# A change to a kernel

A Trainium2 kernel in raw Bass. Each change is traced through the code before it is run; then its result is given, and at the end why.

## The inputs

From the reference program:

~~~python
kernel_name = 'mk_perceiver_d1_seqx_r4_c825d0'
~~~

The reference program's inputs, by name, type and shape:

~~~text
x: float32 [32, 32, 1024]
ctx_4096: float32 [32, 257, 1024]
L0_xattn_Wq: float32 [1024, 1024]
L0_xattn_Wk: float32 [1024, 256]
L0_xattn_Wv: float32 [1024, 256]
L0_xattn_Wo: float32 [1024, 1024]
L0_attn_eta: float32 [1]
L0_ffn_gate_w: float32 [1024, 8]
L0_ffn_expert_w: float32 [8, 1024, 1024]
~~~

## The kernel

This version passes the check below. Parts that the changes do not touch are left out, as marked.

~~~python
from contextlib import ExitStack
import concourse.bass as bass
from concourse import mybir
ALU = mybir.AluOpType
ACT = mybir.ActivationFunctionType
AXX = mybir.AxisListType.X
F32 = mybir.dt.float32
F32R = mybir.dt.float32r
U32 = mybir.dt.uint32
I32 = mybir.dt.int32
P = 128
B = 32
SQ = 32
SK = 257
D = 1024
KC = D // P
# ... lines 17 to 19 left out
NT = B * SQ // P
# ... lines 21 to 23 left out
E = 8
SKP = SK + 1
PASSES = ((0, 0), (0, 1), (1, 0))
SLOT = KC * D
SLOT_BYTES = 4 * SLOT
HIGH0, HIGH1, LOW0, LOW1, STAGE = (i * SLOT_BYTES for i in range(5))
class Shared:
    def __init__(self, nc, ctx):
        sb = lambda *a: ctx.enter_context(nc.sbuf_tensor(*a))
        sem = lambda n: ctx.enter_context(nc.semaphore(n))
        self.ident = sb("ident", [P, P], F32)
        base = nc.sbuf_base
        sb("shared_map", [P, 4 * SLOT + 4 * D], F32)
        self.at = lambda name, offset, shape, dtype=F32: nc.alloc_sbuf_tensor_at(name, shape, dtype, offset=base + offset)
        self.wkv = [self.at("wkv_" + part, HIGH1 + i * SLOT_BYTES // 2, [P, KC, 2 * KV], F32R) for i, part in enumerate("hl")]
        self.cx = self.at("cx", STAGE, [P, 2, 2, D])
        self.oT = self.at("oT", HIGH0, [P, KC, B * SQ])
        self.wo = [self.at("wo_h", HIGH1, [P, KC, D], F32R), self.at("wo_l", LOW1, [P, KC, D], F32R)]
        self.w = [self.at("w_h", HIGH0, [P, 2 * SLOT], F32R), self.at("w_l", LOW0, [P, 2 * SLOT], F32R)]
        self.tiles = sb("tiles", [1, 7, COLS], I32)
        self.banks = [ctx.enter_context(nc.psum_tensor(f"bank{i}", [P, 512], F32)) for i in range(8)]
        self.chunk_loaded = [sem(f"chunk_loaded{c}") for c in range(KC)]
        self.q_stored = [sem("q_stored0"), sem("q_stored1")]
        self.cl_loaded, self.cx_loaded = sem("cl_loaded"), [sem("cx_loaded0"), sem("cx_loaded1")]
        self.w_h_ready, self.w_l_ready = sem("w_h_ready"), sem("w_l_ready")
        self.idx = sb("idx", [P, 2, 2], I32)
        self.xg = self.at("xg", STAGE, [P, 2, D])
        self.idx_loaded, self.xg_loaded = sem("idx_loaded"), sem("xg_loaded")
def pipelined(eng, n, step, head=1, tail=1):
    assert head % 2 == 1
    pairs = (n - head - tail) // 2
    for t in range(head):
        step(t, t % 2)
    with eng.Fori(0, pairs) as i:
        step(2 * i + head, head % 2)
        step(2 * i + head + 1, (head + 1) % 2)
    for t in range(head + 2 * pairs, n):
        step(t, t % 2)
def wait_apart(eng, sem, value, passed):
    eng.wait_ge(sem, value)
    if not known(value):
        eng.sem_inc(passed, 1)
def known(t):
    return isinstance(t, int)
class Norm:
# ... lines 69 to 79 left out
    def on_vector(self, dve, t, out, src):
# ... lines 81 to 85 left out
        return dve.tensor_scalar(out, src, self.mean_var[:, 0:1], self.rstd[:, 0:1], ALU.subtract, ALU.mult)
# ... lines 87 to 94 left out
WKV_SPLIT = {NT - 3: range(KC // 2), NT - 2: range(KC // 2, KC)}
def queries(nc, sh, x, wq, wk, wv, context, q_dram, cl):
    with ExitStack() as ctx:
        sb = lambda *a: ctx.enter_context(nc.sbuf_tensor(*a))
        sem = lambda n: ctx.enter_context(nc.semaphore(n))
        ident, banks, wkv, cx, chunk_loaded, cx_loaded = sh.ident, sh.banks, sh.wkv, sh.cx, sh.chunk_loaded, sh.cx_loaded
        q_stored = sh.q_stored
        wkv_raw = sh.at("wkv_raw", STAGE, [P, KC, 2 * KV])
        wq_raw = sh.at("wq_raw", HIGH0, [P, KC, D])
        wq_s = [sh.at("wq_h", LOW0, [P, KC, D], F32R), sh.at("wq_l", LOW1, [P, KC, D], F32R)]
        x_in = sb("x_in", [P, 2, D], F32)
        xn = sb("xn", [P, 2, D], F32)
        xT = [sb("xT_h", [P, 2, D], F32R), sb("xT_l", [P, 2, D], F32R)]
        q_sb = sb("q_sb", [P, 2, D], F32)
        qT = [sb("qT_h", [P, 2, D], F32R), sb("qT_l", [P, 2, D], F32R)]
# ... lines 110 to 124 left out
        def _(sp):
# ... lines 126 to 128 left out
            for c in range(KC):
                sp.dma_start(wq_raw[:, c, :], wq[c * P:(c + 1) * P, :]).then_inc(chunk_loaded[c], 16)
# ... lines 131 to 134 left out
            def step(t, par):
                if not known(t) or t + 2 < NT:
                    sp.wait_ge(xn_ready, t + 1)
                    load_x(t + 2, par)
            pipelined(sp, NT, step, tail=3)
            sp.dma_start(cl[:, :], context[:, 2 * P, :]).then_inc(sh.cl_loaded, 16)
# ... lines 141 to 144 left out
        def _(pool):
# ... lines 146 to 150 left out
            pipelined(pool, NT, lambda t, par: norm.on_gpsimd(pool, t))
        @block.scalar
        def _(act):
            def xT_high(t, par):
                if not known(t) or t >= 2:
                    act.wait_ge(q_done, 2 * t - 2)
                for h in range(2):
                    act.wait_ge(xT_done, 2 * t + h + 1)
                    act.activation(xT[0][:, par, h * 512:(h + 1) * 512], xT_ps[h][:, :], ACT.Copy).then_inc(xT_h_ready, 1)
            xT_high(0, 0)
            for c in range(KC):
                act.wait_ge(chunk_loaded[c], 16)
                act.activation(wq_s[0][:, c, :], wq_raw[:, c, :], ACT.Copy).then_inc(wq_h_ready, 1)
            def step(t, par):
                if not known(t) or t + 1 < NT:
                    xT_high(t + 1, 1 - par)
                if known(t) and t in WKV_SPLIT:
                    for n in range(2):
                        act.wait_ge(wkv_loaded[n], 16)
                    for c in WKV_SPLIT[t]:
                        act.activation(wkv[0][:, c, :], wkv_raw[:, c, :], ACT.Copy).then_inc(wkv_h_ready, 1)
                for h in range(2):
# ... lines 173 to 175 left out
                    act.activation(q_sb[:, par, h * 512:(h + 1) * 512], q_ps[par][h][:, :], ACT.Copy).then_inc(q_copied, 1)
# ... lines 177 to 180 left out
            def store_q(t, par):
                act.wait_ge(qT_l_ready, t + 1)
                for part in range(2):
                    act.dma_start(q_dram[part, bass.ds(t, 1)].rearrange("a p n -> p (a n)"),
                                  qT[part][:, par, :].bitcast(F32)).then_inc(q_stored[par], 16)
            def qT_high(t, par):
                if not known(t) or t >= 2:
                    act.wait_ge(q_stored[par], (t - par) * 16)
                for h in range(2):
                    act.wait_ge(qT_done, 2 * t + h + 1)
                    o = act.activation(by_batch(qT[0][:, par, :])[:, 4 * h:4 * h + 4],
                                       qT_ps[h][:, :].rearrange("p (m b q) -> p m b q", m=4, q=SQ), ACT.Copy, scale=SCALE)
                    if h == 1:
                        o.then_inc(qT_h_ready, 1)
            pipelined(act, NT, step, head=3, tail=3)
# ... lines 196 to 199 left out
        def _(dve):
# ... lines 201 to 205 left out
            def xT_low(t, par):
                for h in range(2):
                    dve.wait_ge(xT_h_ready, 2 * t + h + 1)
                    dve.tensor_tensor(xT[1][:, par, h * 512:(h + 1) * 512], xT_ps[h][:, :],
                                      xT[0][:, par, h * 512:(h + 1) * 512].bitcast(F32), ALU.subtract).then_inc(xT_l_ready, 1)
            def qT_low(t, par):
# ... lines 212 to 214 left out
                for h in range(2):
                    for m in range(4):
                        o = dve.scalar_tensor_tensor(out=by_batch(qT[1][:, par, :])[:, 4 * h + m],
                                                     in0=qT_ps[h][:, m * P:(m + 1) * P].rearrange("p (b q) -> p b q", q=SQ),
                                                     scalar=SCALE, in1=by_batch(qT[0][:, par, :])[:, 4 * h + m].bitcast(F32),
                                                     op0=ALU.mult, op1=ALU.subtract)
# ... lines 221 to 224 left out
            for c in range(KC):
                dve.wait_ge(wq_h_ready, c + 1)
                dve.tensor_tensor(wq_s[1][:, c, :], wq_raw[:, c, :], wq_s[0][:, c, :].bitcast(F32), ALU.subtract).then_inc(wq_ready, 1)
            def step(t, par):
                if not known(t) or t + 1 < NT:
                    xT_low(t + 1, 1 - par)
                if not known(t) or t + 2 < NT:
                    normalize(t + 2, par)
                if known(t) and t in WKV_SPLIT:
                    for c in WKV_SPLIT[t]:
                        dve.wait_ge(wkv_h_ready, c + 1)
                        dve.tensor_tensor(wkv[1][:, c, :], wkv_raw[:, c, :], wkv[0][:, c, :].bitcast(F32),
                                          ALU.subtract).then_inc(wkv_l_ready, 1)
                if not known(t) or t >= 1:
                    qT_low(t - 1, 1 - par)
            pipelined(dve, NT, step, head=3, tail=3)
            qT_low(7, 1)
        @block.tensor
        def _(pe):
# ... lines 244 to 261 left out
            def step(t, par):
# ... lines 263 to 265 left out
                for k in range(KC):
                    if known(t) and t == 0:
                        pe.wait_ge(wq_ready, k + 1)
                    if k == 4 and (not known(t) or t + 1 < NT):
# ... lines 270 to 279 left out
            pipelined(pe, NT, step, head=3)
# ... lines 281 to 283 left out
def context_rows(context, b):
    return context[bass.ds(b, 1), 0:2 * P, :].rearrange("o (p a) n -> p (o a n)", a=2)
def slot_head(s):
    return s // 4, s % 4
def cat_index(s):
    j, g = slot_head(s)
    return 2 * g + j
def slot_cols(s):
    j, g = slot_head(s)
    return slice((4 * j + g) * DH, (4 * j + g + 1) * DH)
def over_batches(eng, step):
    pipelined(eng, B + 2, step, head=3, tail=5)
class Stages:
    def __init__(self, b):
        self.project = not known(b) or b < B
        self.next = not known(b) or b + 1 < B
        self.heads = not known(b) or 1 <= b <= B
        self.rest = not known(b) or b >= 2
# ... lines 302 to 309 stand in the diff
    with ExitStack() as ctx:
        sb = lambda *a: ctx.enter_context(nc.sbuf_tensor(*a))
        sem = lambda n: ctx.enter_context(nc.semaphore(n))
        ident, banks, wkv, cx, oT, wo_s, chunk_loaded, cx_loaded = (
            sh.ident, sh.banks, sh.wkv, sh.cx, sh.oT, sh.wo, sh.chunk_loaded, sh.cx_loaded)
        half = SLOT_BYTES // 2
        cT = [sh.at("cT_" + part, LOW0 + i * half, [P, 2, KC, 2 * P], F32R) for i, part in enumerate("hl")]
        kT = [sh.at("kT_" + part, LOW1 + i * half, [P, 2, 2, SKP], F32R) for i, part in enumerate("hl")]
        clT = [sh.at("clT_" + part, LOW1 + i * half + 16 * SKP, [P, KC, P], F32R) for i, part in enumerate("hl")]
        zeros = sh.at("zeros", LOW1 + 16 * SKP + 4 * KC * P, [P, 512])
        vl_sb = sh.at("vl_sb", LOW1 + half + 16 * SKP + 4 * KC * P, [B, KV])
        kl = [sh.at("kl_" + part, LOW1 + i * half + 16 * SKP + 4 * KC * P + 4 * 512, [P, 2, B], F32R) for i, part in enumerate("hl")]
        assert 16 * SKP + 4 * KC * P + 4 * 512 + 8 * B <= half
        wo_raw = [sh.at("wo_raw0", STAGE, [P, KC // 2, D]), sh.at("wo_raw1", LOW0, [P, KC // 2, D])]
        wo_loaded = lambda c: wo_raw[c // (KC // 2)][:, c % (KC // 2), :]
        kcat = sb("kcat", [P, 2, 4 * 2, SKP], F32R)
        qcat = sb("qcat", [P, 2, NG, REP * SQ], F32R)
        v_sb = sb("v_sb", [P, 2, 2, KV], F32)
# ... lines 328 to 360 left out
        def queries_stored(eng):
            for par in range(2):
                eng.wait_ge(sh.q_stored[par], 32 * NT // 2)
        block = ctx.enter_context(nc.Block())
        @block.sync
        def _(sp):
# ... lines 367 to 372 left out
            def step(b, par):
# ... lines 374 to 385 left out
                for part, ready in enumerate((kT_h_ready, kT_l_ready)):
                    if part == 0:
                        wait_apart(sp, klast_ready, 2 * b + 2, passed)
                    sp.wait_ge(ready, b + 1)
                    sp.dma_start(k_dram[part, par], kT[part][:, par, :, :].rearrange("p j n -> p (j n)").bitcast(F32)).then_inc(k_stored[part], 16)
                for part in range(2):
                    sp.wait_ge(k_stored[part], 16 * b + 16)
                    for c in (part, part + 2):
                        sp.dma_start(kcat[c * DH:(c + 1) * DH, par, :, :].rearrange("d (g j) n -> d g (j n)", g=4).bitcast(F32),
                                     k_dram[part, par].rearrange("(g d) n -> d g n", g=4)).then_inc(kcat_loaded[par], 16)
# ... lines 396 to 399 left out
            def load_wo(c):
                sp.dma_start(wo_loaded(c), wo[c * P:(c + 1) * P, :]).then_inc(chunk_loaded[c], 16)
            over_batches(sp, step)
        @block.gpsimd
        def _(pool):
            pool.memset(zeros[:, :], 0.0).then_inc(zeros_ready, 1)
            for part in range(2):
                pool.memset(clT[part][:, :, :].bitcast(F32), 0.0).then_inc(pads_ready, 1)
                pool.memset(kT[part][:, :, :, SK:SKP].bitcast(F32), 0.0).then_inc(pads_ready, 1)
# ... lines 409 to 411 left out
            def q_of_batch(b, part):
                return q_dram[part, bass.ds(b // BT, 1), :, bass.ds((b % BT) * NG * SQ, NG * SQ)].rearrange("o (g d) n -> d (o g) n", g=4)
            def step(b, par):
                st = Stages(b)
                if st.project:
# ... lines 417 to 419 left out
                    for part in range(2):
                        pool.tensor_copy(kT[part][:, par, :, SK - 1:SK], kl[part][:, :, bass.ds(b, 1)].bitcast(F32)).then_inc(klast_ready, 1)
# ... lines 422 to 434 left out
        def _(act):
            def context_high(b, par, m):
# ... lines 437 to 439 left out
                act.activation(cT[0][:, par, 2 * m:2 * m + 2, :].rearrange("p a n -> p (a n)"), cT_ps[m % 2][:, :], ACT.Copy).then_inc(cT_h_ready, 1)
            def copy_v(b, par):
# ... lines 442 to 444 left out
                act.activation(v_sb[:, par, :, :].rearrange("p a n -> p (a n)"), v_ps[:, :], ACT.Copy).then_inc(v_copied, 1)
            def split_wo(c):
                act.wait_ge(v_done, B)
                act.wait_ge(chunk_loaded[c], 32)
                act.activation(wo_s[0][:, c, :], wo_loaded(c), ACT.Copy).then_inc(wo_h_ready, 1)
            act.wait_ge(pads_ready, 4)
            act.wait_ge(clT_done, 1)
            act.activation(clT[0][:, :, 0:B], cT_ps[0][:, 0:KC * B].rearrange("p (k b) -> p k b", b=B), ACT.Copy).then_inc(clT_h_ready, 1)
            act.wait_ge(kvl_done, 2)
            act.activation(kl[0][:, :, :].rearrange("p j b -> p (j b)"), k_ps[:, 0:2 * B], ACT.Copy).then_inc(kl_h_ready, 1)
            act.activation(vl_sb[:, :], v_ps[0:B, 0:KV], ACT.Copy).then_inc(vl_copied, 1)
# ... lines 456 to 458 left out
            def step(b, par):
                st = Stages(b)
                for s in range(NG):
# ... lines 462 to 465 left out
                    if s == 3 and st.project:
# ... lines 467 to 469 left out
                        act.activation(kT[0][:, par, :, 0:2 * P], k_ps[:, :].rearrange("p (j n) -> p j n", j=2), ACT.Copy).then_inc(kT_h_ready, 1)
# ... lines 471 to 473 left out
                    if s == 1 and st.rest:
                        act.wait_ge(last_turned, b - 1)
                        act.activation(plT[:, :], v_ps[0:NG, 0:P], ACT.Copy).then_inc(last_copied, 1)
                    if s == 4 and st.rest:
                        act.wait_ge(o_done, b - 1)
                        act.activation(oT[:, :, bass.ds((b - 2) * SQ, SQ)],
                                       o_ps[:, 0:2 * P].rearrange("p (m q) -> p m q", q=SQ), ACT.Copy).then_inc(o_copied, 1)
# ... lines 481 to 488 left out
        def _(dve):
            def context_low(b, par, m):
                dve.wait_ge(cT_h_ready, 4 * b + m + 1)
                high = cT[0][:, par, 2 * m:2 * m + 2, :].rearrange("p a n -> p (a n)").bitcast(F32)
                dve.tensor_tensor(cT[1][:, par, 2 * m:2 * m + 2, :].rearrange("p a n -> p (a n)"), cT_ps[m % 2][:, :],
                                  high, ALU.subtract).then_inc(cT_l_ready, 1)
            dve.wait_ge(clT_h_ready, 1)
            dve.tensor_tensor(clT[1][:, :, 0:B], cT_ps[0][:, 0:KC * B].rearrange("p (k b) -> p k b", b=B),
                              clT[0][:, :, 0:B].bitcast(F32), ALU.subtract).then_inc(clT_l_ready, 1)
            dve.wait_ge(kl_h_ready, 1)
            dve.tensor_tensor(kl[1][:, :, :].rearrange("p j b -> p (j b)"), k_ps[:, 0:2 * B],
                              kl[0][:, :, :].rearrange("p j b -> p (j b)").bitcast(F32), ALU.subtract).then_inc(kl_l_ready, 1)
# ... lines 501 to 503 left out
            def normalize(a, ap, i):
# ... lines 505 to 507 left out
                dve.tensor_scalar(prob[:, ap, i, 0:SK], prob[:, ap, i, 0:SK], rsums[:, i:i + 1], None, ALU.mult).then_inc(prob_ready, 1)
            def step(b, par):
                st = Stages(b)
                for s in range(NG):
# ... lines 512 to 521 left out
                    if s == 3 and st.project:
# ... lines 523 to 525 left out
                        dve.tensor_tensor(kT[1][:, par, :, 0:2 * P], k_ps[:, :].rearrange("p (j n) -> p j n", j=2),
                                          kT[0][:, par, :, 0:2 * P].bitcast(F32), ALU.subtract).then_inc(kT_l_ready, 1)
                    if s % 2 == 1 and st.next:
                        context_low(b + 1, 1 - par, s // 2)
                    for c in wo_chunks(b, s):
                        if c == 0:
                            for part in range(2):
                                dve.wait_ge(k_stored[part], 16 * B)
                        dve.wait_ge(wo_h_ready, c + 1)
                        dve.tensor_tensor(wo_s[1][:, c, :], wo_loaded(c), wo_s[0][:, c, :].bitcast(F32), ALU.subtract).then_inc(wo_l_ready, 1)
            over_batches(dve, step)
        @block.tensor
        def _(pe):
# ... lines 539 to 593 left out
            pe.wait_ge(sh.cl_loaded, 16)
# ... lines 595 to 644 left out
                    if s == 7 and st.next:
                        pe.wait_ge(cT_l_ready, 4 * b + 6)
                        pe.wait_ge(kT_l_ready, b + 1)
                    project(b, par, s, True)
                    if s >= 2 and st.heads:
                        turn_prob(b - 1, 1 - par, s - 2)
                    if s % 2 == 0 and st.next:
                        transpose_context(b + 1, 1 - par, s // 2)
                    if s == 0 and st.project:
                        pe.wait_ge(cT_l_ready, 4 * b + 4)
                    project(b, par, s, False)
                    if s == 6 and st.heads:
                        times_values(b - 1, 1 - par, 0)
                    if s == 2 and st.rest:
                        times_values(b - 2, par, 1)
            over_batches(pe, step)
MT = 2 * NT + E - 1
# ... lines 662 to 675 stand in the diff
        yT = sb("yT", [P, D], F32)
        x3 = sb("x3", [P, 2, D], F32)
        n = sb("n", [P, 2, D], F32)
        x3z = n
        nT = sb("nT", [P, D], F32)
        gate_sb = sb("gate_sb", [P, KC, E], F32)
        eta_sb = sb("eta_sb", [P, 1], F32)
        low = sb("low", [P, 1], F32)
        prob = sb("prob2", [P, SQ], F32)
        psum_row = sb("psum_row", [P, 1], F32)
        scale = sb("scale", [P, 2, 1], F32)
        probT = sb("probT", [P, P], F32)
        logits = sb("logits", [P, E], F32)
        top = sb("top", [P, E], F32)
        top_i = sb("top_i", [P, E], U32)
        gap = sb("gap", [P, 1], F32)
        egap = sb("egap", [P, 1], F32)
# ... lines 693 to 695 left out
        before = sb("before", [P, E], F32)
        ranked = sb("ranked", [P, E], F32)
        row = sb("row", [P, 2, E], F32)
        slot = sb("slot", [P, 2 * NT], I32)
# ... lines 700 to 703 left out
        entries = sb("entries", [P, 4 * NT], I32)
        no_tokens = sb("no_tokens", [P, 2 * ROWS // P], I32)
        counts = sb("counts", [P, E], F32)
        steps128 = sb("steps128", [P, E, NT], F32)
        over = sb("over", [P, E, NT], F32)
# ... lines 709 to 716 left out
        e_f = sb("e_f", [1, 2, COLS], F32)
        f_f = sb("f_f", [1, 2, COLS], F32)
# ... lines 719 to 721 left out
        o_ps, t_ps, r_ps, g_ps, e_ps = banks[0:2], banks[2:4], banks[4:6], banks[6], banks[7]
        x_loaded = [sem("x2_loaded0"), sem("x2_loaded1")]
        small_loaded, slots_cleared = sem("small_loaded"), sem("slots_cleared")
        consts = sem("consts")
        ot_h_ready, ot_l_ready, xo_done, x2_ready, y_ready = sem("ot_h_ready"), sem("ot_l_ready"), sem("xo_done"), sem("x2_ready"), sem("y_ready")
        t_done, t_copied, g_done, low_ready, prob_ready, probT_ready = (
            sem("t_done"), sem("t_copied"), sem("g_done"), sem("low_ready"), sem("prob_ready"), sem("probT_ready"))
        psr_ready, scale_ready, r_done, z_ready, x3_ready, n_ready = (
            sem("psr_ready"), sem("scale_ready"), sem("r_done"), sem("z_ready"), sem("x3_ready"), sem("n_ready"))
        x3_stored = [sem("x3_stored0"), sem("x3_stored1")]
        gate_done, logits_ready, route, gap_ready, egap_ready, both_ready, rank_done, rows_ready = (
            sem("gate_done"), sem("logits_ready"), sem("route"), sem("gap_ready"), sem("egap_ready"), sem("both_ready"),
            sem("rank_done"), sem("rows_ready"))
        scattered, counted, plan, passed = sem("scattered"), sem("counted"), sem("plan"), sem("passed2")
        N_STEPS = NT + 3
        def steps(eng, step):
            pipelined(eng, N_STEPS, step, head=3, tail=4)
# ... lines 739 to 744 stand in the diff
            return 2 * t - 3
        @block.sync
        def _(sp):
            def load_x(t, par):
                sp.dma_start(x_in[:, par, :], x[bass.ts(t, P), :]).then_inc(x_loaded[par], 16)
            load_x(0, 0)
            load_x(1, 1)
            sp.dma_start(gate_sb[:, :, :], gate.rearrange("(c p) e -> p c e", p=P)).then_inc(small_loaded, 16)
            sp.dma_start(eta_sb[:, :], eta.rearrange("(a b) -> a b", a=1).to_broadcast([P, 1])).then_inc(small_loaded, 16)
            sp.wait_ge(consts, 10)
            sp.dma_start(slot_dram.rearrange("(p n) o -> p (n o)", p=P), no_tokens[:, :]).then_inc(slots_cleared, 16)
            def step(t, par):
# ... lines 757 to 765 stand in the diff
                    sp.dma_start(out[bass.ds((t - 2) * P, P), :], x3[:, par, :]).then_inc(x3_stored[par], 16)
            steps(sp, step)
            for par in range(2):
                sp.wait_ge(x3_stored[par], 32 * NT // 2)
        @block.gpsimd
        def _(pool):
            pool.memset(probT[:, :], 0.0).then_inc(consts, 1)
            pool.memset(ones[:, :], 1.0).then_inc(consts, 1)
            pool.memset(before[:, :], 0.0).then_inc(consts, 1)
            pool.iota(no_tokens[:, :], [[1, 2 * ROWS // P]], base=B * SQ, channel_multiplier=2 * ROWS // P).then_inc(consts, 1)
            pool.memset(zero8[:, :], 0.0).then_inc(consts, 1)
            pool.iota(expert_iota[:, :], [[1, E]], base=0, channel_multiplier=0, allow_small_or_imprecise_dtypes=True).then_inc(consts, 1)
            pool.iota(region[:, :], [[B * SQ, E]], base=0, channel_multiplier=0, allow_small_or_imprecise_dtypes=True).then_inc(consts, 1)
            pool.iota(entries[:, :].rearrange("p (t k c) -> p t k c", k=2, c=2)[:, :, :, 0], [[P, NT], [0, 2]], base=0,
                      channel_multiplier=1).then_inc(consts, 1)
            pool.iota(steps128[:, :, :], [[0, E], [P, NT]], base=0, channel_multiplier=0, allow_small_or_imprecise_dtypes=True).then_inc(consts, 1)
            pool.iota(tile_iota[:, :], [[1, COLS]], base=0, channel_multiplier=0, allow_small_or_imprecise_dtypes=True).then_inc(consts, 1)
            pool.wait_ge(consts, 10)
            pool.affine_select(out=earlier[:, :], in_=ones[:, :], compare_op=ALU.is_gt, fill=0.0, base=0,
# ... lines 785 to 804 left out
            def slot_of(t, c):
                return slot[:, bass.ds(2 * t + c, 1)]
# ... lines 807 to 810 left out
            pool.wait_ge(scattered, 16 * 2 * NT)
            pool.dma_start(sh.idx[:, 0, :], slot_dram[0:P, :]).then_inc(sh.idx_loaded, 16)
            pool.wait_ge(x2_ready, 2 * NT)
            for par in range(2):
                pool.wait_ge(x3_stored[par], 32 * NT // 2)
            pool.wait_ge(sh.idx_loaded, 16)
            pool.indirect_dma_start(sh.xg[:, 0, :], None, n_dram, bass.IndirectOffsetOnAxis(ap=sh.idx[:, 0, 0:1], axis=0),
                                    bounds_check=B * SQ - 1, oob_is_err=False).then_inc(sh.xg_loaded, 16)
        @block.scalar
        def _(act):
            def ot_high(t, par):
                if not known(t) or t >= 2:
                    act.wait_ge(xo_done, 2 * t - 2)
                act.activation(ot[0][:, par, :, :], oT[:, :, bass.ds(t * P, P)], ACT.Copy).then_inc(ot_h_ready, 1)
            ot_high(0, 0)
            def copy_turned(dst, number):
                for h in range(2):
                    act.wait_ge(t_done, 2 * number + h + 1)
                    act.activation(dst[:, h * 512:(h + 1) * 512], t_ps[h][:, :], ACT.Copy).then_inc(t_copied, 1)
            def step(t, par):
                if on(t, -1) and on(t, 0):
                    ot_high(t + 1, 1 - par)
                if on(t, 1):
                    if not known(t) or t >= 2:
                        act.wait_ge(g_done, t - 1)
                    copy_turned(yT, turned_before(t))
                if on(t, 2):
                    if not known(t) or t >= 3:
                        act.wait_ge(gate_done, t - 2)
                    copy_turned(nT, turned_before(t) + (1 if on(t, 1) else 0))
                if on(t, 3):
                    act.wait_ge(gap_ready, t - 2)
                    act.activation(egap[:, :], gap[:, :], ACT.Exp).then_inc(egap_ready, 1)
                if on(t, 1):
# ... lines 845 to 854 stand in the diff
            def ot_low(t, par):
                dve.wait_ge(ot_h_ready, t + 1)
                dve.tensor_tensor(ot[1][:, par, :, :], oT[:, :, bass.ds(t * P, P)], ot[0][:, par, :, :].bitcast(F32), ALU.subtract).then_inc(ot_l_ready, 1)
            ot_low(0, 0)
            dve.wait_ge(consts, 11)
            dve.wait_ge(small_loaded, 32)
            def step(t, par):
                if on(t, 1):
                    dve.wait_ge(x_loaded[1 - par], (t - 2 + par) * 8 + 16)
                    if not known(t) or t >= 3:
                        dve.wait_ge(x3_ready, 2 * (t - 3) + 2)
                    for h in range(2):
                        dve.wait_ge(xo_done, 2 * (t - 1) + h + 1)
                        dve.tensor_tensor(x2[:, 1 - par, h * 512:(h + 1) * 512], o_ps[h][:, :], x_in[:, 1 - par, h * 512:(h + 1) * 512], ALU.add).then_inc(x2_ready, 1)
                    dve.wait_ge(x2_ready, 2 * t)
                    norm2.on_vector(dve, t - 1, y[:, 1 - par, :], x2[:, 1 - par, :]).then_inc(y_ready, 1)
                if on(t, 2):
                    if not known(t) or t >= 4:
                        dve.wait_ge(x3_stored[par], (t - 2 - par) * 16)
                    wait_apart(dve, scale_ready, t - 1, passed)
                    for h in range(2):
                        dve.wait_ge(r_done, 2 * (t - 2) + h + 1)
                        dve.scalar_tensor_tensor(out=x3z[:, par, h * 512:(h + 1) * 512], in0=r_ps[h][:, :], scalar=scale[:, par, :],
                                                 in1=y[:, par, h * 512:(h + 1) * 512], op0=ALU.mult, op1=ALU.add).then_inc(z_ready, 1)
                if on(t, 3):
                    route_tile(t - 3)
                if on(t, 2):
                    dve.wait_ge(x3_ready, 2 * (t - 2) + 2)
# ... lines 883 to 891 stand in the diff
                    dve.wait_ge(g_done, t)
                    dve.tensor_reduce(low[:, :], g_ps[:, 0:SQ], AXX, ALU.min).then_inc(low_ready, 1)
                    dve.wait_ge(prob_ready, t)
                    dve.reciprocal(scale[:, 1 - par, :], psum_row[:, :]).then_inc(psr_ready, 1)
                    if not known(t) or t >= 2:
                        dve.wait_ge(r_done, 2 * (t - 1))
                    for b in range(BT):
                        q = slice(b * SQ, (b + 1) * SQ)
                        o = dve.transpose(probT[q, q], prob[q, :])
                    o.then_inc(probT_ready, 1)
                    dve.wait_ge(psr_ready, t)
                    dve.tensor_scalar(scale[:, 1 - par, :], scale[:, 1 - par, :], eta_sb[:, 0:1], None, ALU.mult).then_inc(scale_ready, 1)
            def chain(o, count):
                o.then_inc(route, 1)
                wait_apart(dve, route, count, passed)
            def route_tile(t):
                c = 12 * t
                dve.wait_ge(gate_done, t + 1)
                chain(dve.tensor_copy(logits[:, :], e_ps[:, 0:E]), c + 1)
                chain(dve.max(top[:, :], logits[:, :]), c + 2)
                dve.tensor_tensor(gap[:, :], top[:, 1:2], top[:, 0:1], ALU.subtract).then_inc(gap_ready, 1)
# ... lines 913 to 917 left out
            def rank_tile(t):
# ... lines 919 to 923 left out
                dve.tensor_tensor(weight[1], egap[:, :], weight[0], ALU.mult)
# ... lines 925 to 927 left out
                chain(dve.tensor_tensor(row[:, :, :], hot[:, :, :], ranked[:, :].unsqueeze(1).to_broadcast([P, 2, E]), ALU.mult), c + 10)
                chain(dve.tensor_reduce(slot_f[:, :], row[:, :, :], AXX, ALU.add), c + 11)
                chain(dve.tensor_copy(slot[:, bass.ds(2 * t, 2)], slot_f[:, :]), c + 12)
# ... lines 931 to 933 left out
            def then(o):
                pc[0] += 1
                o.then_inc(plan, 1)
                dve.wait_ge(plan, pc[0])
            dve.wait_ge(counted, 1)
            then(dve.tensor_copy(counts[:, :], e_ps[:, 0:E]))
            then(dve.tensor_tensor(over[:, :, :], counts[:, :].unsqueeze(2).to_broadcast([P, E, NT]), steps128[:, :, :], ALU.is_gt))
            then(dve.tensor_reduce(n_tiles[:, :], over[:, :, :], AXX, ALU.add))
            then(dve.tensor_scalar(n_tiles1[:, :], n_tiles[:, :], 1.0, None, ALU.max))
            then(dve.tensor_tensor_scan(first[:, :], n_tiles1[:, :], zero8[:, :], 0.0, ALU.add, ALU.add))
            then(dve.tensor_tensor(f_f[:, 0, :], tile_iota[:, :], first[0:1, E - 1:E].to_broadcast([1, COLS]), ALU.is_lt))
            then(dve.tensor_copy(tiles[:, 3, :], f_f[:, 0, :]))
            then(dve.tensor_copy(tiles[:, 4, :], first[0:1, E - 1:E].to_broadcast([1, COLS])))
            then(dve.tensor_tensor(first[:, :], first[:, :], n_tiles1[:, :], ALU.subtract))
            first_b = first[0:1, :].unsqueeze(1).to_broadcast([1, COLS, E])
            then(dve.tensor_tensor(reached[:, :, :], tile_iota[:, :].unsqueeze(2).to_broadcast([1, COLS, E]), first_b, ALU.is_ge))
            then(dve.tensor_tensor(start[:, :, :], reached[:, :, :], first_b, ALU.mult))
            then(dve.tensor_reduce(e_f[:, 0, :], reached[:, :, :], AXX, ALU.add))
            then(dve.tensor_reduce(e_f[:, 1, :], start[:, :, :], AXX, ALU.max))
            then(dve.tensor_scalar(f_f[:, 0, :], e_f[:, 0, :], -1.0, None, ALU.add))
            then(dve.tensor_tensor(f_f[:, 1, :], tile_iota[:, :], e_f[:, 1, :], ALU.subtract))
            then(dve.tensor_copy(tiles[:, 0, :], f_f[:, 0, :]))
            then(dve.tensor_copy(tiles[:, 1, :], f_f[:, 1, :]))
            then(dve.memset(only[:, :], 0.0))
# ... lines 958 to 963 stand in the diff
            then(dve.tensor_scalar(e_f[:, 0, :], f_f[:, 1, :], 1.0, None, ALU.is_equal))
            then(dve.tensor_tensor(e_f[:, 0, :], e_f[:, 0, :], e_f[:, 1, :], ALU.mult))
            then(dve.tensor_copy(tiles[:, 5, :], e_f[:, 0, :]))
            then(dve.tensor_copy(tiles[:, 6, :], only[:, :]))
        @block.tensor
        def _(pe):
            def product(t, par, unit):
                h = unit // 4
                if unit == 0:
                    pe.wait_ge(ot_l_ready, t + 1)
                if unit % 4 == 0 and (not known(t) or t >= 1):
                    pe.wait_ge(x2_ready, 2 * (t - 1) + h + 1)
                for k in range(unit % 4 * 2, unit % 4 * 2 + 2):
                    for m, (a, b) in enumerate(PASSES):
                        o = pe.matmul(o_ps[h][:, :], ot[a][:, par, k, :], wo_s[b][:, k, h * 512:(h + 1) * 512],
                                      start=(k == 0 and m == 0), stop=(k == KC - 1 and m == 2))
                if unit % 4 == 3:
                    o.then_inc(xo_done, 1)
# ... lines 982 to 1028 left out
            pe.wait_ge(rows_ready, NT)
            pe.matmul(e_ps[:, 0:E], ones[:, :], before[:, :], start=True, stop=True).then_inc(counted, 1)
def experts(nc, sh, expert_w, n_dram, slot_dram, out):
    with ExitStack() as ctx:
        sb = lambda *a: ctx.enter_context(nc.sbuf_tensor(*a))
        sem = lambda n: ctx.enter_context(nc.semaphore(n))
        ident, banks, w, tiles, chunk_loaded, w_h_ready, w_l_ready = (
            sh.ident, sh.banks, sh.w, sh.tiles, sh.chunk_loaded, sh.w_h_ready, sh.w_l_ready)
        raw = sb("raw", [P, KC, D], F32)
        gT = [sb("gT_h", [P, 2, D], F32R), sb("gT_l", [P, 2, D], F32R)]
        idx, xg, idx_loaded, xg_loaded = sh.idx, sh.xg, sh.idx_loaded, sh.xg_loaded
        idx_out = sb("idx_out", [P, 2, 2], I32)
        acc = sh.at("acc", STAGE + 8 * D, [P, 2, D])
        t_ps, y_ps = banks[0:2], [banks[2:4], banks[4:6]]
        gT_done, gT_h_ready, gT_l_ready = sem("gT_done"), sem("gT_h_ready"), sem("gT_l_ready")
        idx_out_loaded, acc_loaded, y_done, acc_ready, written = (
            sem("idx_out_loaded"), sem("acc_loaded"), sem("y_done"), sem("acc_ready"), sem("written"))
        passed = sem("passed3")
        def entry(eng, i, what, most):
            return eng.value_load(tiles[0:1, what, bass.ds(i, 1)], min_val=0, max_val=most)
        def steps(eng, step):
            def step_if_used(i, par):
                if known(i) and i < E:
                    step(i, par)
                else:
                    with eng.If(entry(eng, i, 3, 1) > 0):
                        step(i, par)
            pipelined(eng, MT, step_if_used, head=3, tail=2)
        block = ctx.enter_context(nc.Block())
        @block.sync
        def _(sp):
            def load_chunk(e, c):
                sp.dma_start(raw[:, c, :], expert_w[bass.ds(e, 1), c * P:(c + 1) * P, :].rearrange("o p n -> p (o n)")).then_inc(chunk_loaded[c], 16)
# ... lines 1062 to 1070 stand in the diff
        @block.gpsimd
        def _(pool):
            def first_row(i):
                e = entry(pool, i, 0, E - 1)
                j = entry(pool, i, 1, COLS - E)
                return pool.snap(e * (B * SQ) + j * P, min_val=0, max_val=ROWS - P)
            def load_idx(dst, i, par):
                return pool.dma_start(dst[:, par, :], slot_dram[bass.ds(first_row(i), P), :])
            def gather(i, par):
                wait_apart(pool, idx_loaded, 16 * i + 16, passed)
                pool.indirect_dma_start(xg[:, par, :], None, n_dram, bass.IndirectOffsetOnAxis(ap=idx[:, par, 0:1], axis=0),
                                        bounds_check=B * SQ - 1, oob_is_err=False).then_inc(xg_loaded, 16)
            load_idx(idx, 1, 1).then_inc(idx_loaded, 16)
            pool.wait_ge(xg_loaded, 16)
            gather(1, 1)
            load_idx(idx, 2, 0).then_inc(idx_loaded, 16)
            load_idx(idx_out, 0, 0).then_inc(idx_out_loaded, 16)
            pool.wait_ge(xg_loaded, 32)
# ... lines 1089 to 1108 left out
        def _(act):
            def rows_high(i, par):
                if not known(i) or i >= 2:
                    act.wait_ge(y_done, 2 * i - 2)
                for h in range(2):
                    act.wait_ge(gT_done, 2 * i + h + 1)
                    act.activation(gT[0][:, par, h * 512:(h + 1) * 512], t_ps[h][:, :], ACT.Copy).then_inc(gT_h_ready, 1)
            def split_high(e, slot, half):
                for c in range(half * KC // 2, (half + 1) * KC // 2):
                    act.wait_ge(chunk_loaded[c], 16 * e + 48)
                    act.activation(w[0][:, bass.ds(slot + c * D, D)], raw[:, c, :], ACT.Copy).then_inc(w_h_ready, 1)
            rows_high(0, 0)
            def step(i, par):
                e = entry(act, i, 0, E - 1)
                for half, what in ((1, 5), (0, 2), (1, 6)):
                    if what == 2:
                        rows_high(i + 1, 1 - par)
                    flag = entry(act, i, what, 1)
                    with act.If(flag > 0):
                        if half == 0 and (not known(i) or i >= 1):
                            act.wait_ge(y_done, 2 * i)
                        split_high(e + 1, (e + 1) % 2 * SLOT, half)
            steps(act, step)
        @block.vector
        def _(dve):
            def rows_low(i, par):
                for h in range(2):
# ... lines 1136 to 1146 stand in the diff
                for half, what in ((1, 5), (0, 2), (1, 6)):
                    if what == 2:
# ... lines 1149 to 1155 stand in the diff
                    cols = slice(h * 512, (h + 1) * 512)
                    dve.scalar_tensor_tensor(out=acc[:, par, cols], in0=y_ps[par][h][:, :], scalar=idx_out[:, par, 1:2].bitcast(F32),
                                             in1=acc[:, par, cols], op0=ALU.mult, op1=ALU.add).then_inc(acc_ready, 1)
            steps(dve, step)
        @block.tensor
        def _(pe):
            def turn(i, par):
                pe.wait_ge(xg_loaded, 16 * i + 16)
                for k in range(KC):
                    if k % 4 == 0 and (not known(i) or i >= 1):
                        pe.wait_ge(gT_l_ready, 2 * i - 1 + k // 4)
                    o = pe.transpose(t_ps[k // 4][:, k % 4 * P:(k % 4 + 1) * P], xg[:, par, k * P:(k + 1) * P], ident[:, :])
                    if k % 4 == 3:
                        o.then_inc(gT_done, 1)
            turn(0, 0)
            def step(i, par):
                e = entry(pe, i, 0, E - 1)
                slot = pe.snap(e % 2 * SLOT, min_val=0, max_val=SLOT)
                pe.wait_ge(w_l_ready, KC * e + KC)
# ... lines 1175 to 1177 left out
                for unit in range(KC):
# ... lines 1179 to 1181 left out
                    for k in range(unit % 4 * 2, unit % 4 * 2 + 2):
                        for n, (a, b) in enumerate(PASSES):
                            o = pe.matmul(y_ps[par][h][:, :], gT[a][:, par, k * P:(k + 1) * P],
                                          w[b][:, bass.ds(slot + (k * D + h * 512), 512)],
# ... lines 1186 to 1189 left out
def program(nc, x, context, wq, wk, wv, wo, eta, gate, expert_w, out):
    scratch = lambda name, shape, dt: nc.dram_tensor(name, shape, dt, kind="Internal").ap()
    q_dram = scratch("q_scratch", [2, NT, P, D], F32)
    k_dram = scratch("k_scratch", [2, 2, P, 2 * SKP], F32)
    vlast_dram = scratch("vlast_scratch", [B, NG, KV], F32)
    n_dram = scratch("n_scratch", [B * SQ, D], F32)
    slot_dram = scratch("slot_scratch", [ROWS, 2], I32)
    with ExitStack() as ctx:
        sh = Shared(nc, ctx)
        with nc.sbuf_tensor("cl", [B, D], F32) as cl:
            queries(nc, sh, x, wq, wk, wv, context, q_dram, cl)
            cross_attention(nc, sh, context, wo, q_dram, k_dram, vlast_dram, cl)
        mixing(nc, sh, x, eta, gate, expert_w, out, n_dram, slot_dram)
        experts(nc, sh, expert_w, n_dram, slot_dram, out)
def kernel(**inputs):
# ... lines 1205 to 1209 left out
    arrays = {
        "x": np.asarray(inputs["x"]).reshape(B * SQ, D),
        "context": np.asarray(inputs["ctx_4096"]),
        "wq": np.ascontiguousarray(np.asarray(wq).reshape(D, 2, 4, REP, DH).transpose(0, 1, 3, 2, 4).reshape(D, D)),
        "wk": np.asarray(inputs["L0_xattn_Wk"]),
        "wv": np.asarray(inputs["L0_xattn_Wv"]),
        "wo": np.ascontiguousarray(np.asarray(wo).reshape(2, 4, REP, DH, D).transpose(0, 2, 1, 3, 4).reshape(D, D)),
        "eta": np.asarray(inputs["L0_attn_eta"]),
        "gate": np.asarray(inputs["L0_ffn_gate_w"]),
        "expert_w": np.asarray(inputs["L0_ffn_expert_w"]),
# ... lines 1220 to 1222 left out
    out = nc.dram_tensor("out_x", (B * SQ, D), F32, kind="ExternalOutput").ap()
    program(nc, *args, out)
    r = run(nc, [{f"in_{k}": a for k, a in arrays.items()}], core_ids=[0])
    return r.results[0]["out_x"].reshape(B, SQ, D)
~~~

## The check

Each version is built for the chip and then run in the instruction-level simulator with its race detector on. The run must end, and the outputs must be finite and agree with the reference within bounds. A version can fail by a data race, a semaphore race, a deadlock, NaN or inf, wrong values, a read of memory that it has not written, or a refusal by the build. The simulator fills memory that was never written with NaN and refuses most reads of bytes that still belong to an earlier tile. The race detector takes semaphore waits and drains, with what follows from them, as order. Queue order serves between TensorE's matmuls and transposes, except in the row-tile case below; on another engine it does not order a compute instruction's write after an earlier compute instruction's read, whatever the distance. It also counts as data races, when nothing orders them, two engines on one PSUM bank and 32-partition quadrant, reads included; two matmuls from different row tiles of one tiling mode into one bank and quadrant; and two Pool instructions in which different Q7 cores both read or both write the same 16 partitions, the cores being counted from each operand's start partition. A wait on an engine's compute instruction covers its earlier compute instructions. Most reads of SBUF or PSUM bytes last written under another tensor's name are refused, padding included.

## Change 1, to the kernel above

~~~diff
--- before.py
+++ after.py
@@ -302,8 +302,8 @@
 def wo_chunks(b, s):
     if known(b) and b == B and s >= 2:
         return [s - 2]
-    if known(b) and b == B + 1 and s == 4:
-        return [6, 7]
+    if known(b) and b == B + 1 and s in (1, 2):
+        return [s + 5]
     return []
 TURNED_BY_SCALAR = (1, 4, 6)
 def cross_attention(nc, sh, context, wo, q_dram, k_dram, vlast_dram, cl):
@@ -662,14 +662,19 @@
 AHEAD = 3
 COLS = MT + AHEAD
 ROWS = (E - 1) * B * SQ + (COLS - E + 1) * P
+def split_low(dve, sh, e, c, raw):
+    high, low = (part[:, e * SLOT + c * D:e * SLOT + (c + 1) * D] for part in sh.w)
+    dve.wait_ge(sh.w_h_ready, KC * e + c + 1)
+    dve.tensor_tensor(low, raw[:, c, :], high.bitcast(F32), ALU.subtract).then_inc(sh.w_l_ready, 1)
 def mixing(nc, sh, x, eta, gate, expert_w, out, n_dram, slot_dram):
     with ExitStack() as ctx:
         sb = lambda *a: ctx.enter_context(nc.sbuf_tensor(*a))
         sem = lambda n: ctx.enter_context(nc.semaphore(n))
         ident, banks, oT, wo_s, chunk_loaded = sh.ident, sh.banks, sh.oT, sh.wo, sh.chunk_loaded
         w_h_ready, w_l_ready, tiles = sh.w_h_ready, sh.w_l_ready, sh.tiles
-        raw = sh.at("expert0_raw", LOW0, [P, KC, D])
-        expert0 = [sh.w[part][:, 0:SLOT].rearrange("p (c n) -> p c n", n=D) for part in range(2)]
+        raw = [sh.at("expert0_raw", LOW0, [P, KC, D]), sh.at("expert1_raw", LOW1, [P, KC, D])]
+        first_experts = [[sh.w[part][:, e * SLOT:(e + 1) * SLOT].rearrange("p (c n) -> p c n", n=D) for part in range(2)]
+                         for e in range(2)]
         ot = [sb("ot_h", [P, 2, KC, P], F32R), sb("ot_l", [P, 2, KC, P], F32R)]
         x_in, x2 = sh.at("x_in2", STAGE, [P, 2, D]), sh.at("x2", STAGE + 8 * D, [P, 2, D])
         y = sb("y", [P, 2, D], F32)
@@ -739,6 +744,8 @@
         def on(t, lag):
             return not known(t) or 0 <= t - lag < NT
         block = ctx.enter_context(nc.Block())
+        def halves(n):
+            return [(n // 2, n % 2 * KC // 2 + c) for c in range(KC // 2)] if 0 <= n < 4 else []
         def turned_before(t):
             if known(t):
                 return sum((0 <= s - 1 < NT) + (0 <= s - 2 < NT) for s in range(t))
@@ -757,9 +764,12 @@
                 if (not known(t) or t >= 1) and (not known(t) or t + 1 < NT) and not (known(t) and t < 1):
                     sp.wait_ge(x2_ready, 2 * t)
                     load_x(t + 1, 1 - par)
-                if known(t) and t == 2:
+                if known(t) and t in (2, NT):
+                    e = int(t == NT)
+                    if e == 1:
+                        sp.wait_ge(xo_done, 2 * NT)
                     for c in range(KC):
-                        sp.dma_start(raw[:, c, :], expert_w[0, c * P:(c + 1) * P, :]).then_inc(chunk_loaded[c], 16)
+                        sp.dma_start(raw[e][:, c, :], expert_w[e, c * P:(c + 1) * P, :]).then_inc(chunk_loaded[c], 16)
                 if on(t, 2):
                     sp.wait_ge(n_ready, t - 1)
                     sp.dma_start(n_dram[bass.ds((t - 2) * P, P), :], n[:, par, :]).then_inc(x3_stored[par], 16)
@@ -845,10 +855,10 @@
                     act.wait_ge(low_ready, t)
                     act.activation(prob[:, :], g_ps[:, 0:SQ], ACT.Exp, bias=low[:, 0:1], scale=-1.0,
                                    accum_out=psum_row[:, :]).then_inc(prob_ready, 1)
-                for c in range(4 * (t - NT + 1), 4 * (t - NT + 2)) if known(t) and NT - 1 <= t <= NT else ():
+                for e, c in halves(t - (NT - 1)) if known(t) else ():
                     act.wait_ge(ot_l_ready, NT)
-                    act.wait_ge(chunk_loaded[c], 48)
-                    act.activation(expert0[0][:, c, :], raw[:, c, :], ACT.Copy).then_inc(w_h_ready, 1)
+                    act.wait_ge(chunk_loaded[c], 48 + 16 * e)
+                    act.activation(first_experts[e][0][:, c, :], raw[e][:, c, :], ACT.Copy).then_inc(w_h_ready, 1)
             steps(act, step)
         @block.vector
         def _(dve):
@@ -883,9 +893,8 @@
                     norm3.on_vector(dve, t - 2, n[:, par, :], x3[:, par, :]).then_inc(n_ready, 1)
                 if on(t, -1) and on(t, 0):
                     ot_low(t + 1, 1 - par)
-                for c in range(4 * (t - NT), 4 * (t - NT + 1)) if known(t) and NT <= t <= NT + 1 else ():
-                    dve.wait_ge(w_h_ready, c + 1)
-                    dve.tensor_tensor(expert0[1][:, c, :], raw[:, c, :], expert0[0][:, c, :].bitcast(F32), ALU.subtract).then_inc(w_l_ready, 1)
+                for e, c in halves(t - NT) if known(t) else ():
+                    split_low(dve, sh, e, c, raw[e])
                 if on(t, 3):
                     rank_tile(t - 3)
                 if on(t, 1):
@@ -958,6 +967,8 @@
             then(dve.tensor_tensor(only[:, 0:COLS - 1], f_f[:, 0, 1:COLS], f_f[:, 0, 0:COLS - 1], ALU.is_gt))
             then(dve.tensor_scalar(e_f[:, 0, :], f_f[:, 1, :], 0.0, None, ALU.is_equal))
             then(dve.tensor_scalar(e_f[:, 1, :], f_f[:, 0, :], float(E - 1), None, ALU.is_lt))
+            then(dve.tensor_scalar(f_f[:, 0, :], f_f[:, 0, :], 0.0, None, ALU.is_gt))
+            then(dve.tensor_tensor(e_f[:, 1, :], e_f[:, 1, :], f_f[:, 0, :], ALU.mult))
             then(dve.tensor_tensor(f_f[:, 0, :], e_f[:, 0, :], e_f[:, 1, :], ALU.mult))
             then(dve.tensor_copy(tiles[:, 2, :], f_f[:, 0, :]))
             then(dve.tensor_tensor(only[:, :], only[:, :], f_f[:, 0, :], ALU.mult))
@@ -1062,9 +1073,9 @@
             sp.wait_ge(xg_loaded, 32)
             for c in range(KC):
                 if c >= 2:
-                    sp.wait_ge(chunk_loaded[c - 2], 64)
-                load_chunk(1, c)
-            with sp.Fori(2, E) as e:
+                    sp.wait_ge(chunk_loaded[c - 2], 80)
+                load_chunk(2, c)
+            with sp.Fori(3, E) as e:
                 for c in range(KC):
                     sp.wait_ge(w_l_ready, KC * e - KC + c + 1)
                     load_chunk(e, c)
@@ -1136,11 +1147,14 @@
                     dve.wait_ge(gT_h_ready, 2 * i + h + 1)
                     dve.tensor_tensor(gT[1][:, par, h * 512:(h + 1) * 512], t_ps[h][:, :],
                                       gT[0][:, par, h * 512:(h + 1) * 512].bitcast(F32), ALU.subtract).then_inc(gT_l_ready, 1)
-            def split_low(e, slot, half):
+            def split_lows(e, slot, half):
                 for c in range(half * KC // 2, (half + 1) * KC // 2):
                     dve.wait_ge(w_h_ready, KC * e + c + 1)
                     dve.tensor_tensor(w[1][:, bass.ds(slot + c * D, D)], raw[:, c, :],
                                       w[0][:, bass.ds(slot + c * D, D)].bitcast(F32), ALU.subtract).then_inc(w_l_ready, 1)
+            raw1 = sh.at("expert1_raw_2", LOW1, [P, KC, D])
+            for c in range(KC // 2, KC):
+                split_low(dve, sh, 1, c, raw1)
             rows_low(0, 0)
             def step(i, par):
                 e = entry(dve, i, 0, E - 1)
@@ -1149,7 +1163,7 @@
                         rows_low(i + 1, 1 - par)
                     flag = entry(dve, i, what, 1)
                     with dve.If(flag > 0):
-                        split_low(e + 1, (e + 1) % 2 * SLOT, half)
+                        split_lows(e + 1, (e + 1) % 2 * SLOT, half)
                 wait_apart(dve, acc_loaded, 16 * i + 16, passed)
                 for h in range(2):
                     wait_apart(dve, y_done, 2 * i + h + 1, passed)
~~~

### Trace

1. The diff, in order.
 - `wo_chunks`: chunks 6 and 7 move from (b=33, s=4) to (33, 1) and (33, 2).
 - New `split_low(dve, sh, e, c, raw)`: reads `raw` and `w_h`, writes `w_l`, waits on `w_h_ready`, increments `w_l_ready`.
 - `mixing` allocations: `raw` becomes a pair, `expert0_raw` at LOW0 and `expert1_raw` at LOW1.
 - `halves(n)`: a list of (expert, chunk).
 - Sync: at t == NT it waits `xo_done` and loads expert 1.
 - Scalar and vector in `mixing`: the splits go through `halves`.
 - Plan: two more operations clear the flags for expert 0's tiles.
 - `experts` sync: the preload starts at expert 2, the loop at 3.
 - `experts` vector: `split_lows`, a new name `expert1_raw_2` at LOW1, and four splits in front of `rows_low`.

2. Addresses. SLOT is 8 * 1024 = 8192 elements, 32 KiB per partition. HIGH0 = 0, HIGH1 = 32 KiB, LOW0 = 64 KiB, LOW1 = 96 KiB, STAGE = 128 KiB. `w_h` spans HIGH0 and HIGH1, `w_l` spans LOW0 and LOW1. Expert 1's `high` and `low` slices begin at element 8192, so they lie at HIGH1 and LOW1, where `wo_h` and `wo_l` were. The raw of expert 1 lies exactly under its low part, and each chunk is subtracted in place.

3. `wo_chunks`. For b = 32, s = 2..7 gives chunks 0..5; for b = 33, s = 1 gives 6 and s = 2 gives 7. All eight appear once and in order, so `wo_h_ready >= c + 1` keeps its counts. Chunks 6 and 7 of `wo_l` take bytes 24576 to 32768 of LOW1, over `vl_sb` and `kl_l`. Does a late reader of `kl_l` remain? Pool's `tensor_copy` of `kl` precedes the `klast_ready` count that sync waits for before the `k_stored` DMA, and vector waits `k_stored[part] >= 16 * B` at c = 0. That closes `kl`. The call sites of `split_wo`, `load_wo` and the store of `vl_sb` are left out; nothing printed conflicts.

4. Trips in `mixing`. N_STEPS = 11, head 3, tail 4: the loop covers t = 3..6, and t = 7, 8, 9, 10 are known. Scalar calls `halves(t - 7)`: t = 7 gives expert 0 chunks 0..3, t = 8 expert 0 chunks 4..7 (`1 * 8 // 2 = 4`), t = 9 expert 1 chunks 0..3, t = 10 expert 1 chunks 4..7. Early known trips give negative n and an empty list. `w_h_ready` reaches 16. Vector calls `halves(t - 8)`: t = 8, 9 do expert 0, t = 10 does expert 1 chunks 0..3. `w_l_ready` reaches 12. Chunks 4..7 of expert 1 remain for `experts`.

5. Is LOW1 or HIGH1 overwritten while the output projection reads `wo_s`? At t = 8 sync waits `xo_done >= 16`, the second half of tile 7, before the DMA. Scalar writes HIGH1 only after `chunk_loaded[c] >= 48 + 16 = 64`, which follows that DMA. Both overwrites are ordered after the matmuls. Expert 0's write to HIGH0 keeps its `ot_l_ready >= NT` wait.

6. Can the new `xo_done` wait deadlock? Tile 7's product needs `ot_l_ready >= 8` (vector, t = 6) and `x2_ready >= 14` (vector, t = 7). Vector at t = 7 waits `x3_stored[1] >= 64`, four stores of tiles 1 and 3, the last issued by sync at t = 5. Nothing there needs sync's t = 8 stores. The printed waits form no cycle.

7. Chunk counts: wq 16, wo 32, expert 0 48, expert 1 64, expert 2 80. `split_high` waits `16 * e + 48`, which is 80 for e = 2, and the preload's `80` on chunk c - 2 agrees. In the loop, e = 3 waits `w_l_ready >= 16 + c + 1`, which is expert 2's split of the same raw chunk. TensorE's first wait for expert 1, `KC * 1 + KC = 16`, is met once the four leftover splits finish.

8. Plan flags. `f_f[:, 0]` becomes (e > 0) after `tiles[:, 0]`, `only` and the `< E - 1` test have used it, and is then overwritten by the product. Columns 2, 5 and 6 all receive the factor, since `e_f[:, 1]` holds it. So tiles of expert 0 skip the split of expert 1, as the two preparations require. Each operation is chained by `then`, so there is no read-after-write gap on vector.

9. The leftover splits in `experts`: `raw1 = sh.at("expert1_raw_2", LOW1, [P, KC, D])`, then `for c in range(KC // 2, KC): split_low(dve, sh, 1, c, raw1)`. The wait is `w_h_ready >= 8 + c + 1`, i.e. 13..16, which scalar supplied in t = 10. The data is therefore present in time. Who wrote those bytes, and under which name? `sh.at` calls `nc.alloc_sbuf_tensor_at(name, ...)`, so it makes a separate tensor at the same offset.

10. For c = 4, the `tensor_tensor` reads `raw[:, 4, :]` of `expert1_raw_2`, bytes LOW1 + 16384 to LOW1 + 20480. Their last writer is sync's DMA `raw[e][:, c, :]` with e = 1, into the tensor named `expert1_raw`. Vector at t = 10 touched only chunks 0..3 of LOW1. No instruction writes through `expert1_raw_2`. The check refuses most reads of bytes last written under another tensor's name. Same address and same shape do not change the owner. Other buffers that cross phases, such as `sh.xg` and `sh.idx`, are one tensor made in `Shared` and used by both.

11. Does any branch avoid that read? The loop stands before `rows_low(0, 0)` and before any `If`, so it runs on every schedule and every input. The other operand, `w_h`, was written under `w_h` by `first_experts[1][0]`, a view of `sh.w`, so only the raw operand is at fault.

12. Weighing. The counts, in-place overwrites, flags and waits agree in the printed lines, and no race or cycle appears ahead of this point. The read through `expert1_raw_2` is certain. The forecast is a refused read, of bytes that still belong to `expert1_raw`, at the first leftover split in `experts`.

Verdict before the run: it reads memory that it has not written, or goes out of bounds (chance of passing: 4 in 100).

### Result

The version read memory that it had not written, or went out of bounds.

~~~text
RuntimeError: Attempt to read data for sbuf tensor expert1_raw_2_8753 (id: 123) accessed memory that's potentially conflicting with
  - expert1_raw_4429 (line 37, 
~~~

## Trying a fix

Step 10 found it: `expert1_raw_2` (id 123) is the second name, `expert1_raw` the DMA's; the message is cut after "line 37". One tensor in `Shared` serves both phases. Separately, sync awaits the counts of 48, for which scalar waits, before it loads expert 1.

~~~diff
--- before.py
+++ after.py
@@ -49,4 +49,5 @@
         self.idx = sb("idx", [P, 2, 2], I32)
         self.xg = self.at("xg", STAGE, [P, 2, D])
+        self.raw1 = self.at("expert1_raw", LOW1, [P, KC, D])
         self.idx_loaded, self.xg_loaded = sem("idx_loaded"), sem("xg_loaded")
 def pipelined(eng, n, step, head=1, tail=1):
@@ -673,5 +674,5 @@
         ident, banks, oT, wo_s, chunk_loaded = sh.ident, sh.banks, sh.oT, sh.wo, sh.chunk_loaded
         w_h_ready, w_l_ready, tiles = sh.w_h_ready, sh.w_l_ready, sh.tiles
-        raw = [sh.at("expert0_raw", LOW0, [P, KC, D]), sh.at("expert1_raw", LOW1, [P, KC, D])]
+        raw = [sh.at("expert0_raw", LOW0, [P, KC, D]), sh.raw1]
         first_experts = [[sh.w[part][:, e * SLOT:(e + 1) * SLOT].rearrange("p (c n) -> p c n", n=D) for part in range(2)]
                          for e in range(2)]
@@ -769,4 +770,6 @@
                     if e == 1:
                         sp.wait_ge(xo_done, 2 * NT)
+                        for c in range(KC):
+                            sp.wait_ge(chunk_loaded[c], 48)
                     for c in range(KC):
                         sp.dma_start(raw[e][:, c, :], expert_w[e, c * P:(c + 1) * P, :]).then_inc(chunk_loaded[c], 16)
@@ -1153,7 +1156,6 @@
                     dve.tensor_tensor(w[1][:, bass.ds(slot + c * D, D)], raw[:, c, :],
                                       w[0][:, bass.ds(slot + c * D, D)].bitcast(F32), ALU.subtract).then_inc(w_l_ready, 1)
-            raw1 = sh.at("expert1_raw_2", LOW1, [P, KC, D])
             for c in range(KC // 2, KC):
-                split_low(dve, sh, 1, c, raw1)
+                split_low(dve, sh, 1, c, sh.raw1)
             rows_low(0, 0)
             def step(i, par):
~~~

The four leftover splits now read the tensor that the DMA wrote, and the address alias takes no new space. Sync's waits for 48 concern loads it issued at t = 2, so they add no cycle, and they put the increments to 64 after the counted ones. The remaining risk is a fault that the refused read hid, in the left-out users of `wo_chunks` or in the phase change. Chance of passing: 84 in 100.

The patched version passed the check.

The run confirms that the shared tensor cures the refused read; the patched version was not run on a chip. The waits for 48 hold sync's later loads and stores until expert 0's chunks land. The shared tensor itself changes no address, access or order; for the refused read the patch only quiets the check. The change keeps all its parts.

## Why change 1 failed

The rule is the check's own: most reads of bytes last written under another tensor's name are refused, and this one was. The earlier kernel wrote and read `expert0_raw` within `mixing` under one name.

By the code a chip would not be harmed by the second name (not run). Base, shape and dtype agree, scalar waits `chunk_loaded[c]` at 64 before it increments `w_h_ready`, and vector waits `w_h_ready` at 13 to 16.

The trace in hindsight. The forecast holds for the right cause. Step 10 decided it, and step 11 showed that the read lies outside every `If`.

Recounted: expert 1 starts at element 8192. Vector's `halves(t - 8)` leaves chunks 4 to 7 of expert 1 after t = 10. `x3_stored[1]` needs 64. The chunk loads count 64 for expert 1 and 80 for expert 2.

Step 3 left `split_wo`, `load_wo` and the store of `vl_sb` open, because their call sites are not printed. The patched version keeps the same `wo_chunks`, `halves` and flags, so its pass settles those parts for the check. It adds sync's waits for 48, so its pass does not show whether the chunk counts of step 7 were ordered well enough without them. It settles nothing about the chip.

To carry over. When a change carries a buffer placed by address from one phase into a later one, check that the later read uses the same tensor object that was written. Under this check, a new `sh.at` name at the same offset has no written bytes of its own until something is written through it.
